# A change to a kernel

A Trainium2 kernel in Tile for eight cores. Each change is traced through the code before it is run; then its result is given, and at the end why.

## The inputs

From the reference program:

~~~python
kernel_name = 'mk_hybrid_d1_jaxref_r8_ecb210'
~~~

The reference program's inputs, by name, type and shape, before any split over the cores:

~~~text
L0_attn_a_x: bfloat16 [4, 1024, 128]
L0_attn_a_Wk: bfloat16 [128, 128]
L0_attn_a_Wq: bfloat16 [128, 128]
L0_attn_a_Wv: bfloat16 [128, 128]
L0_attn_a_Wo: bfloat16 [128, 128]
L0_attn_a_bo: bfloat16 [128]
L0_attn_a_kln_w: bfloat16 [8]
L0_attn_a_kln_b: bfloat16 [8]
L0_attn_a_qln_w: bfloat16 [8]
L0_attn_a_qln_b: bfloat16 [8]
L0_attn_b_ternary_factor_u: bfloat16 [1024, 128]
L0_attn_b_ternary_factor_v: bfloat16 [1024, 128]
L0_ffn_ln1_g: bfloat16 [128]
L0_ffn_ln1_b: bfloat16 [128]
L0_ffn_attn_w: bfloat16 [128, 128]
L0_ffn_ln2_g: bfloat16 [128]
L0_ffn_ln2_b: bfloat16 [128]
L0_ffn_gate_w: bfloat16 [8, 128]
L0_ffn_gate_proj: bfloat16 [8, 512, 128]
L0_ffn_up_proj: bfloat16 [8, 512, 128]
L0_ffn_down_proj: bfloat16 [8, 128, 512]
~~~

## The kernel

This version passes the check below. Parts that the changes do not touch are left out, as marked.

~~~python
from functools import partial as F_
from itertools import chain
import ml_dtypes
import numpy as np
import concourse.tile as tile
from concourse import bass, mybir
from concourse.kernels.custom_comms.operand import DstId, remote_transfer
from concourse.libnrt import (
    PhysicalAddress,
    get_dma_mask_from_physical,
    logical_to_physical_core_id,
)
F32 = mybir.dt.float32
BF = mybir.dt.bfloat16
HF = mybir.dt.float16
AF = mybir.ActivationFunctionType
ALU = mybir.AluOpType
AX = mybir.AxisListType
ET = mybir.EngineType
EPS = 1e-5
GROUPS = [list(range(8))]
SAFE = 75.0
def input_shard_spec():
    return {
        "L0_attn_a_x": (("core_a", "core_b"), None, None),
        "L0_attn_b_ternary_factor_u": ("hbm", None),
        "L0_attn_b_ternary_factor_v": ("hbm", None),
    }
# ... lines 29 to 46 left out
def kernel(tc, ins, outs):
    nc = tc.nc
    out = outs[0][:]
    W = {k[3:]: v[:] for k, v in ins.items()}
    x = W["attn_a_x"]
    pid = nc.partition_id()
    par = pid % 2
    cst, id32 = _consts()
    V, S, G, PE = nc.vector, nc.scalar, nc.gpsimd, nc.tensor
    from contextlib import ExitStack
    with ExitStack() as st:
        con = st.enter_context(tc.tile_pool(name="con", bufs=1))
        psF = st.enter_context(tc.tile_pool(name="psF", bufs=2, space=bass.MemoryType.PSUM))
        psV = st.enter_context(tc.tile_pool(name="psV", bufs=4, space=bass.MemoryType.PSUM))
        sm = st.enter_context(tc.tile_pool(name="sm", bufs=2))
        pd = st.enter_context(tc.tile_pool(name="pd", bufs=2, space=bass.MemoryType.DRAM))
        pstk = ExitStack()
        pf1 = pstk.enter_context(tc.tile_pool(name="pf", bufs=2))
        rst = ExitStack()
        raw = rst.enter_context(tc.tile_pool(name="raw", bufs=1))
        def vps(shape, dt=F32, nm="v"):
            return psV.tile(shape, dt, name=nm, tag="v")
        def fps(nm="f"):
            return psF.tile([128, 2, 512], F32, name=nm, tag="f")
        S.preload_act_table_set("natural_log_exp_and_others")
        xall = raw.tile([128, 8, 128], BF, name="xall")
        nc.sync.dma_start(out=xall[:, 0:4], in_=x[0, 0:512].rearrange("(n p) e -> p n e", p=128))
        nc.scalar.dma_start(out=xall[:, 4:8], in_=x[0, 512:1024].rearrange("(n p) e -> p n e", p=128))
        epst = con.tile([128, 1], F32, name="epst")
        mhalf = con.tile([128, 16], F32, name="mhalf")
        V.memset(epst[:], EPS)
        V.memset(mhalf[:], -0.5)
        LD = nc.sync.dma_start
        ident = con.tile([128, 128], BF, name="ident")
        LD(out=ident[:], in_=nc.inline_tensor(cst["ident"], name="c_ident")[:])
        identh = con.tile([128, 128], HF, name="identh")
        V.tensor_copy(out=identh[:], in_=ident[:])
        wqk = raw.tile([128, 2, 128], BF, name="wqk")
        LD(out=wqk[:, 1], in_=W["attn_a_Wk"])
        LD(out=wqk[:, 0], in_=W["attn_a_Wq"])
        hblk = raw.tile([128, 128], BF, name="hblk")
        LD(out=hblk[:], in_=nc.inline_tensor(cst["hblk"], name="c_hblk")[:])
        wv = raw.tile([128, 128], BF, name="wv")
        LD(out=wv[:], in_=W["attn_a_Wv"])
        hmask = raw.tile([128, 24], BF, name="hmask")
        LD(out=hmask[:], in_=nc.inline_tensor(cst["hmask"], name="c_hmask")[:])
        prm = raw.tile([128, 4, 8], BF, name="prm")
        for i, nm in enumerate(("qln_w", "qln_b", "kln_w", "kln_b")):
            LD(out=prm[:, i], in_=W["attn_a_" + nm].unsqueeze(0).broadcast_to([128, 8]))
        qkp = raw.tile([128, 4], F32, name="qkp")
        causal2 = raw.tile([128, 2, 64], BF, name="causal2")
        LD(out=causal2[:], in_=nc.inline_tensor(cst["causal"], name="c_causal")[:].rearrange("o p f -> p o f"))
        causal = raw.tile([128, 2, 32], BF, name="causal")
# ... lines 100 to 103 left out
        aw = raw.tile([128, 128], BF, name="aw")
        LD(out=aw[:], in_=W["ffn_attn_w"])
        gw = raw.tile([8, 128], BF, name="gw")
        LD(out=gw[:], in_=W["ffn_gate_w"])
        wgn = raw.tile([128, 32, 128], BF, name="wgn")
        wun = raw.tile([128, 32, 128], BF, name="wun")
        wdn = raw.tile([128, 8, 512], BF, name="wdn")
        lnp = con.tile([128, 4], BF, name="lnp")
        wo = raw.tile([128, 128], BF, name="wo")
        bo = raw.tile([128, 128], BF, name="bo")
        id32t = con.tile([128, 128], F32, name="id32t")
        xq = raw.tile([128, 2, 2, 128], BF, name="xq")
        xqv = x[0].rearrange("(m q p b) e -> p q m b e", m=2, q=128, p=2, b=2)
        for hf in range(2):
# ... lines 118 to 122 left out
            if hf == 0:
# ... lines 124 to 126 left out
                for i, nm in enumerate(("ln1_g", "ln1_b", "ln2_g", "ln2_b")):
                    LD(out=lnp[:, i : i + 1], in_=W["ffn_" + nm].unsqueeze(1))
                LD(
                    out=xq[:].rearrange("q m b e -> q m (b e)"),
                    in_=xqv[bass.ds(par, 1)].rearrange("o q m b e -> (o q) m (b e)"),
                )
        fu, fv = W["attn_b_ternary_factor_u"], W["attn_b_ternary_factor_v"]
        fun = con.tile([128, 4, 128], BF, name="fun")
        fvn = con.tile([128, 4, 128], BF, name="fvn")
        LD(out=fun[:], in_=fu.rearrange("(n p) e -> p n e", p=128))
        LD(out=fvn[:], in_=fv.rearrange("(n p) e -> p n e", p=128))
        lnp32 = con.tile([128, 4], F32, name="lnp32")
        xo = con.tile([128, 2, 2, 256], HF, name="xo")
        xr = [con.tile([128, 256], HF, name=f"xr{m}") for m in range(2)]
        gr = [con.tile([128, 256], HF, name=f"gr{m}") for m in range(2)]
        gs = [con.tile([128, 256], HF, name=f"gs{m}") for m in range(2)]
        orv = [con.tile([128, 8, 256], BF, name=f"orv{m}") for m in range(2)]
        omine = [con.tile([128, 256], BF, name=f"omine{m}") for m in range(2)]
        wgT = con.tile([128, 32, 128], HF, name="wgT")
        wuT = con.tile([128, 32, 128], HF, name="wuT")
        wdT = con.tile([128, 32, 128], HF, name="wdT")
        awT = con.tile([128, 128], HF, name="awT")
        gwT = con.tile([128, 8], F32, name="gwT")
        fuT = con.tile([128, 4, 128], HF, name="fuT")
        fvT = con.tile([128, 4, 128], HF, name="fvT")
        def prep_weights():
            tp = vps([128, 1024], BF)
            PE.transpose(tp[:, 0:128], aw[:], ident[:])
            PE.transpose(tp[:, 128:136], gw[:], ident[0:8, 0:8])
            V.tensor_copy(out=awT[:], in_=tp[:, 0:128])
            V.tensor_copy(out=gwT[:], in_=tp[:, 128:136])
            V.tensor_copy(out=lnp32[:], in_=lnp[:])
            yield
            wdnv = wdn[:].rearrange("h e (c i) -> h (e c) i", c=4)
            for o in range(4):
                for src, dst in ((wgn, wgT), (wun, wuT), (wdnv, wdT)):
                    tp = vps([128, 8, 128], BF)
                    for i in range(8):
                        PE.transpose(tp[:, i], src[:, 8 * o + i], ident[:])
                    V.tensor_copy(out=dst[:, 8 * o : 8 * o + 8], in_=tp[:])
                    yield
            tp = vps([128, 8, 128], BF)
            for i in range(4):
                PE.transpose(tp[:, i], fun[:, i], ident[:])
                PE.transpose(tp[:, 4 + i], fvn[:, i], ident[:])
            V.tensor_copy(out=fuT[:], in_=tp[:, 0:4])
            V.tensor_copy(out=fvT[:], in_=tp[:, 4:8])
            yield
        def bn(xt, nb, nm):
            s6 = sm.tile([128, nb, 6], F32, name="s6" + nm)
            mv = sm.tile([128, nb, 2], F32, name="mv" + nm)
            for i in range(nb):
                V.bn_stats(out=s6[:, i], in_=xt[:, i])
                V.bn_aggr(out=mv[:, i], in_=s6[:, i])
            return mv
        x1 = con.tile([128, 4, 128], F32, name="x1")
        x2 = con.tile([128, 4, 128], F32, name="x2")
        A = {}
        SC = float(1.0 / np.sqrt(8.0))
        def attn_setup(pa):
            wm = sm.tile([128, 32], F32, name="wm")
            V.tensor_reduce(
                out=wm[:], in_=wqk[:].rearrange("p a (h s) -> p (a h) s", s=8), axis=AX.X, op=ALU.add
            )
            A["wqkc"] = pa.tile([128, 2, 128], HF, name="wqkc")
            V.scalar_tensor_tensor(
                out=A["wqkc"][:].rearrange("p a (h s) -> p (a h) s", s=8),
                in0=wm[:].unsqueeze(2).broadcast_to([128, 32, 8]), scalar=-0.125,
                in1=wqk[:].rearrange("p a (h s) -> p (a h) s", s=8), op0=ALU.mult, op1=ALU.add,
            )
            pm = sm.tile([128, 4, 8], F32, name="pm")
            V.tensor_tensor(
                out=pm[:], in0=prm[:], in1=hmask[:, 16:24].unsqueeze(1).broadcast_to([128, 4, 8]), op=ALU.mult
            )
            V.tensor_reduce(out=qkp[:], in_=pm[:], axis=AX.X, op=ALU.add)
            A["wqm"] = sm.tile([128, 2, 16], F32, name="wqm")
            for a in range(2):
                V.tensor_tensor(
                    out=A["wqm"][:, a], in0=hmask[:, 0:16], in1=qkp[:, a : a + 1].broadcast_to([128, 16]), op=ALU.mult
                )
            A["kT"] = pa.tile([128, 1024], HF, name="kT")
            A["qm"] = pa.tile([128, 16, 2, 256], HF, name="qm")
            A["va"] = pa.tile([128, 8, 16, 9], BF, name="va")
            V.memset(A["va"][:, :, :, 8:9], 1.0)
            A["xb"] = pa.tile([128, 4, 128], F32, name="xb")
        def guard(pa):
            s2 = sm.tile([128, 4, 8], F32, name="g_s2")
            V.tensor_tensor(out=s2[:], in0=prm[:], in1=prm[:], op=ALU.mult)
            t = sm.tile([128, 4], F32, name="g_t")
            V.tensor_reduce(out=t[:, 0:2], in_=s2[:, 0:4:2], axis=AX.X, op=ALU.max)
            V.tensor_reduce(out=t[:, 2:4], in_=s2[:, 1:4:2], axis=AX.X, op=ALU.add)
            V.tensor_scalar(out=t[:, 0:2], in0=t[:, 0:2], scalar1=8.0, scalar2=None, op0=ALU.mult)
            half = sm.tile([128, 4], F32, name="g_half")
            V.memset(half[:], 0.5)
            G.tensor_tensor(out=t[:], in0=t[:], in1=half[:], op=ALU.pow)
            V.tensor_tensor(out=t[:, 0:2], in0=t[:, 0:2], in1=t[:, 2:4], op=ALU.add)
            V.tensor_tensor(out=t[:, 2:3], in0=t[:, 0:1], in1=t[:, 1:2], op=ALU.mult)
            V.tensor_scalar(
                out=t[:, 3:4], in0=t[:, 2:3], scalar1=SAFE * float(np.sqrt(8.0)), scalar2=None, op0=ALU.is_le
            )
            A["flag"] = pa.tile([128, 1], mybir.dt.int32, name="flag")
            V.tensor_scalar(out=A["flag"][:], in0=t[:, 3:4], scalar1=0.0, scalar2=None, op0=ALU.is_equal)
            A["x1s"] = pa.tile([128, 4, 128], F32, name="x1s")
            V.memset(A["x1s"][:], 0.0)
        def attn_true_max(pa):
            kT, qm, va = A["kT"], A["qm"], A["va"]
            mk = pa.tile([128, 2, 512], BF, name="mk_n")
            nc.sync.dma_start(
                out=mk[:].rearrange("p b k -> p (b k)"),
                in_=nc.inline_tensor(cst["cneg"], name="c_cneg")[:][bass.ds(par, 1)].rearrange("o p f -> p (o f)"),
            )
            ss = pa.tile([128, 1024], F32, name="ss")
            Ps = pa.tile([128, 1024], BF, name="Ps")
            PT = pa.tile([128, 8, 128], BF, name="PT")
            mx = pa.tile([128, 2], F32, name="mx")
            os_ = pa.tile([128, 128], HF, name="os")
            osT = pa.tile([128, 128], HF, name="osT")
            for m in range(2):
                nk = 512 * (m + 1)
                for b in range(2):
                    with tc.For_i(0, 16) as h:
                        sp = fps("sp")
                        for a in range(m + 1):
                            PE.matmul(
                                sp[:, a], lhsT=qm[:, bass.ds(h, 1), m, 128 * b : 128 * b + 128].rearrange("p o q -> p (o q)"),
                                rhs=kT[:, 512 * a : 512 * a + 512], start=True, stop=True,
                            )
                        V.tensor_tensor(out=ss[:, 512 * m : nk], in0=sp[:, m], in1=mk[:, b], op=ALU.add)
                        if m:
                            V.tensor_copy(out=ss[:, 0:512], in_=sp[:, 0])
                        V.tensor_reduce(out=mx[:, 0:1], in_=ss[:, 0:nk], axis=AX.X, op=ALU.max)
                        V.tensor_scalar(out=mx[:, 0:1], in0=mx[:, 0:1], scalar1=-SC, scalar2=None, op0=ALU.mult)
                        S.activation(Ps[:, 0:nk], ss[:, 0:nk], AF.Exp, scale=SC, bias=mx[:, 0:1])
                        tp = vps([128, 8, 128], BF)
                        for kb in range(nk // 128):
                            PE.transpose(tp[:, kb], Ps[:, 128 * kb : 128 * kb + 128], ident[:])
                        V.tensor_copy(out=PT[:, 0 : nk // 128], in_=tp[:, 0 : nk // 128])
                        av = vps([128, 9])
                        for kb in range(nk // 128):
                            PE.matmul(
                                av[:], lhsT=PT[:, kb], rhs=va[:, kb, bass.ds(h, 1)].rearrange("p o s -> p (o s)"),
                                start=(kb == 0), stop=(kb == nk // 128 - 1),
                            )
                        V.reciprocal(out=mx[:, 1:2], in_=av[:, 8:9])
                        V.tensor_scalar(
                            out=os_[:, bass.ds(h * 8, 8)], in0=av[:, 0:8], scalar1=mx[:, 1:2], scalar2=None, op0=ALU.mult
                        )
                    tp = vps([128, 128], HF)
                    PE.transpose(tp[:], os_[:], identh[:])
                    V.tensor_copy(out=osT[:], in_=tp[:])
                    po = vps([128, 128])
                    PE.matmul(po[:], lhsT=osT[:], rhs=wo[:], start=True, stop=True)
                    V.tensor_tensor(out=A["x1s"][:, 2 * m + b], in0=po[:], in1=A["xb"][:, 2 * m + b], op=ALU.add)
            V.memset(qm[:], 0.0)
        def attn_pro(pa, m):
            xm = xall[:, 4 * m : 4 * m + 4]
            mv = bn(xm, 4, "0")
            rs = sm.tile([128, 4], F32, name="rs0")
            S.activation(rs[:], mv[:, :, 1], AF.Ln, bias=epst[:])
            S.activation(rs[:], rs[:], AF.Exp, scale=-0.5)
            if m == 0:
                attn_setup(pa)
            yield
            xn = pa.tile([128, 4, 128], HF, name=f"xn{m}")
            tp = vps([128, 4, 128], HF)
            for i in range(4):
                V.tensor_scalar(
                    out=xn[:, i], in0=xm[:, i], scalar1=mv[:, i, 0:1], scalar2=rs[:, i : i + 1],
                    op0=ALU.subtract, op1=ALU.mult,
                )
                PE.transpose(tp[:, i], xn[:, i], identh[:])
            xnT = pa.tile([128, 512], HF, name=f"xnT{m}")
            V.tensor_copy(out=xnT[:], in_=tp[:].rearrange("p n e -> p (n e)"))
            yield
            kq = fps("kq")
            kqf = kq[:].rearrange("p a b -> p (a b)")[:, 0:768]
            xnqc = pa.tile([128, 256], HF, name=f"xnqc{m}")
            PE.matmul(kq[:, 0], lhsT=A["wqkc"][:, 1], rhs=xnT[:], start=True, stop=True)
            V.tensor_copy(
                out=xnqc[:].rearrange("e (b q) -> e b q", b=2),
                in_=xnT[:].rearrange("e (q p b) -> e p b q", q=128, p=2, b=2)[:, bass.ds(par, 1)].rearrange(
                    "e o b q -> e (o b) q"
                ),
            )
            PE.matmul(kq[:, 1, 0:256], lhsT=A["wqkc"][:, 0], rhs=xnqc[:], start=True, stop=True)
            sq = pa.tile([128, 768], HF, name=f"sq{m}")
            S.activation(sq[:], kqf, AF.Square, scale=0.25)
            yield
            lv = pa.tile([128, 768], F32, name=f"lv{m}")
            for lo, hi in ((0, 512), (512, 768)):
                vp = vps([128, hi - lo], F32, "vp")
                PE.matmul(vp[:], lhsT=hblk[:], rhs=sq[:, lo:hi], start=True, stop=True)
                S.activation(lv[:, lo:hi], vp[:], AF.Ln, bias=epst[:])
            S.activation(lv[:], lv[:], AF.Exp, scale=-0.5)
            yield
            vv = vps([128, 4, 128])
            for i in range(4):
                PE.matmul(vv[:, i], lhsT=xnT[:, 128 * i : 128 * i + 128], rhs=wv[:], start=True, stop=True)
            V.tensor_copy(
                out=A["va"][:, 4 * m : 4 * m + 4, :, 0:8], in_=vv[:].rearrange("p n (h s) -> p n h s", s=8)
            )
            yield
            z = pa.tile([128, 768], HF, name=f"z{m}")
            V.tensor_tensor(out=z[:], in0=kqf, in1=lv[:], op=ALU.mult)
            V.tensor_scalar(
                out=A["kT"][:, 512 * m : 512 * m + 512], in0=z[:, 0:512], scalar1=qkp[:, 2:3], scalar2=qkp[:, 3:4],
                op0=ALU.mult, op1=ALU.add,
            )
            for j in range(16):
                (G if j >= 10 else V).tensor_scalar(
                    out=A["qm"][:, j, m], in0=z[:, 512:768], scalar1=A["wqm"][:, 0, j : j + 1],
                    scalar2=A["wqm"][:, 1, j : j + 1], op0=ALU.mult, op1=ALU.add,
                )
            G.tensor_tensor(
                out=A["xb"][:, 2 * m : 2 * m + 2], in0=xq[:, m],
                in1=bo[:].unsqueeze(1).broadcast_to([128, 2, 128]), op=ALU.add,
            )
            yield
        def attn_scores(pp, m):
            kT, qm, va = A["kT"], A["qm"], A["va"]
            av = vps([128, 2, 16, 16], F32, "av")
            first = True
            prev = None
            def do_av(kb, Pv):
                nonlocal first
                for h in range(16):
                    for b in range(2):
                        PE.matmul(
                            av[:, b, h, 0:9], lhsT=Pv[:, h, b], rhs=va[:, kb, h], start=first,
                            stop=(kb == 4 * m + 3), skip_group_check=True,
                        )
                        first = False
            for kb in range(4 * m + 4):
                kd = kb - 4 * m
                qlo = 32 * kd if kd > 0 else 0
                n = 128 - qlo
                P = pp.tile([128, 32, 128], BF, name="P")
                if qlo:
                    G.memzero(P[:, :, 0:qlo])
                nh = 4 if kd <= 1 else 8
                for hp in range(16 // nh):
                    sc = fps("sc")
                    w = nh * n
                    for a in range(2):
                        for hh in range(nh // 2):
                            h = nh * hp + a * (nh // 2) + hh
                            PE.matmul(
                                sc[:, a, hh * 2 * n : (hh + 1) * 2 * n].rearrange("p (b q) -> p b q", b=2),
                                lhsT=kT[:, 128 * kb : 128 * kb + 128],
                                rhs=qm[:, h, m].rearrange("p (b q) -> p b q", b=2)[:, :, qlo:128],
                                start=True, stop=True, skip_group_check=True,
                            )
                    S.activation(
                        P[:, 2 * nh * hp : 2 * nh * (hp + 1), qlo:128].rearrange("p (a c) q -> p a c q", a=2),
                        sc[:, :, 0:w].rearrange("p a (c q) -> p a c q", q=n),
                        AF.Exp, scale=SC,
                    )
                if kd >= 0:
                    reg = P[:].rearrange("p (h b) q -> p h b q", b=2)[:, :, :, qlo : qlo + 32]
                    V.tensor_tensor(
                        out=reg, in0=reg, in1=causal[:].unsqueeze(1).broadcast_to([128, 16, 2, 32]), op=ALU.mult
                    )
                if prev:
                    do_av(*prev)
                prev = (kb, P[:].rearrange("p (h b) q -> p h b q", b=2))
                yield
            do_av(*prev)
            A["av"] = av
            yield
        def attn_tail(m):
            av = A["av"]
            rc = sm.tile([128, 2, 16], F32, name="rc")
            V.reciprocal(out=rc[:], in_=av[:, :, :, 8])
            o = sm.tile([128, 2, 128], HF, name="o")
            V.tensor_tensor(
                out=o[:].rearrange("p b (h s) -> p b h s", s=8), in0=av[:, :, :, 0:8],
                in1=rc[:].unsqueeze(3).broadcast_to([128, 2, 16, 8]), op=ALU.mult,
            )
            yield
            tp = vps([128, 2, 128], HF)
            for b in range(2):
                PE.transpose(tp[:, b], o[:, b], identh[:])
            oT = sm.tile([128, 2, 128], HF, name="oT")
            V.tensor_copy(out=oT[:], in_=tp[:])
            yield
            po = vps([128, 2, 128])
            for b in range(2):
                PE.matmul(po[:, b], lhsT=oT[:, b], rhs=wo[:], start=True, stop=True)
            V.tensor_tensor(
                out=x1[:, 2 * m : 2 * m + 2], in0=po[:], in1=A["xb"][:, 2 * m : 2 * m + 2], op=ALU.add
            )
            V.copy_predicated(
                out=x1[:, 2 * m : 2 * m + 2].rearrange("p n e -> p (n e)"),
                mask=A["flag"][:].broadcast_to([128, 256]),
                data=A["x1s"][:, 2 * m : 2 * m + 2].rearrange("p n e -> p (n e)"),
            )
            yield
        def rstd(out_, in_, n, act_rs):
            if act_rs:
                S.activation(out_, in_, AF.Ln)
                S.activation(out_, out_, AF.Exp, scale=-0.5)
            else:
                with tc.high_priority():
                    G.tensor_tensor(out=out_, in0=in_, in1=mhalf[:, 0:n], op=ALU.pow)
        def ffn_pro(pf, xt, R, use_exp=False, act_rs=False):
            mv = bn(xt, 2, "f")
            vv = sm.tile([128, 2, 2], F32, name="vv")
            V.tensor_scalar(out=vv[:, 0], in0=mv[:, :, 1], scalar1=EPS, scalar2=None, op0=ALU.add)
            V.tensor_scalar(
                out=vv[:, 1], in0=mv[:, :, 1], scalar1=1.0 + EPS, scalar2=EPS * EPS, op0=ALU.mult, op1=ALU.add
            )
            rr = sm.tile([128, 2, 2], F32, name="rr")
# ... lines 439 to 441 left out
            y = pf.tile([128, 2, 128], F32, name="y")
            l1 = pf.tile([128, 2, 128], HF, name="l1")
# ... lines 444 to 457 left out
            l1T = pf.tile([128, 2, 128], HF, name="l1T")
# ... lines 459 to 464 left out
            h = pf.tile([128, 2, 128], F32, name="h")
            V.tensor_tensor(out=h[:], in0=hp[:], in1=y[:], op=ALU.add)
            R["acc"] = pf.tile([128, 2, 128], F32, name="acc")
            G.tensor_tensor(out=R["acc"][:], in0=h[:], in1=xt, op=ALU.add)
            mv2 = bn(h, 2, "g")
            r2 = sm.tile([128, 2], F32, name="r2")
# ... lines 471 to 474 left out
            t0 = pf.tile([128, 2, 128], F32, name="t0")
# ... lines 476 to 484 left out
            tT = R["tT"] = pf.tile([128, 256], HF, name="tT")
            tT32 = pf.tile([128, 256], F32, name="tT32")
# ... lines 487 to 498 left out
            lg = sm.tile([128, 2, 8], F32, name="lg")
            V.tensor_copy(out=lg[:], in_=lp[:])
            top = sm.tile([128, 2, 8], F32, name="top")
            for i in range(2):
                V.max(out=top[:, i], in_=lg[:, i])
            s12 = sm.tile([128, 2, 1], F32, name="s12")
            V.tensor_tensor(out=s12[:], in0=top[:, :, 0:1], in1=top[:, :, 1:2], op=ALU.add)
            cw = R["cw"] = sm.tile([128, 2, 8], F32, name="cw")
# ... lines 507 to 509 left out
            mk = sm.tile([128, 2, 8], F32, name="mk")
# ... lines 511 to 520 left out
        def ffn_both(pf, R, xouts, need, done):
            items = [(m, e) for m in range(2) for e in range(8)]
            st_g, st_a = {}, {}
            def gate(m, e):
                if e == 0:
                    need(m)
                gp = fps("g")
                gv = gp[:].rearrange("p a f -> p (a f)").rearrange("p (c n) -> p c n", n=256)
                for c in range(4):
                    PE.matmul(gv[:, c], lhsT=wgT[:, 4 * e + c], rhs=R[m]["tT"][:], start=True, stop=True)
                sg = st_g[m, e] = pf.tile([128, 4, 256], HF, name="sg", bufs=3)
                S.activation(sg[:], gv, AF.Silu)
            def up_(m, e):
                act = st_a[m, e] = pf.tile([128, 4, 256], HF, name="act", bufs=3)
                for c0 in (0, 2):
                    up = vps([128, 2, 256])
                    for c in range(2):
                        PE.matmul(up[:, c], lhsT=wuT[:, 4 * e + c0 + c], rhs=R[m]["tT"][:], start=True, stop=True)
                    V.tensor_tensor(out=act[:, c0 : c0 + 2], in0=up[:], in1=st_g[m, e][:, c0 : c0 + 2], op=ALU.mult)
            def down(m, e):
                act, cw, acc = st_a[m, e], R[m]["cw"], R[m]["acc"]
                op = vps([128, 2, 128], F32, "op")
                for i in range(2):
                    for c in range(4):
                        PE.matmul(
                            op[:, i], lhsT=act[:, c, 128 * i : 128 * i + 128], rhs=wdT[:, 4 * e + c],
                            start=(c == 0), stop=(c == 3), skip_group_check=True,
                        )
                if e >= 6:
                    for i in range(2):
                        V.scalar_tensor_tensor(
                            out=xouts[m][:, i] if e == 7 else acc[:, i], in0=op[:, i], scalar=cw[:, i, e : e + 1],
                            in1=acc[:, i], op0=ALU.mult, op1=ALU.add,
                        )
                    if e == 7:
                        done(m)
                else:
                    oe = pf.tile([128, 2, 128], F32, name="oe", bufs=3)
                    for i in range(2):
                        S.mul(oe[:, i], op[:, i], cw[:, i, e : e + 1])
                    G.tensor_tensor(out=acc[:], in0=acc[:], in1=oe[:], op=ALU.add)
            gate(*items[0])
            yield
            for k, it in enumerate(items):
                if k + 1 < len(items):
                    gate(*items[k + 1])
                yield
                up_(*it)
                yield
                if k:
                    down(*items[k - 1])
                yield
            down(*items[-1])
            yield
        def mix(main, *others):
            for _ in main:
                for o in others:
                    next(o, None)
            for o in others:
                for _ in o:
                    pass
        def spread(g, n):
            for _ in g:
                for _ in range(n):
                    yield
        def wait_(n, g):
            for _ in range(n):
                yield
            yield from g
        def mix2(main, *others):
            for _ in main:
                for o in others:
                    next(o, None)
        def run(g):
            for _ in g:
                pass
        def b_pro(cc, xt, m):
            xm = xt[:, 2 * m : 2 * m + 2]
            mv = bn(xm, 2, "b")
            rb = sm.tile([128, 2], F32, name="rb")
            V.tensor_scalar(out=rb[:], in0=mv[:, :, 1], scalar1=EPS, scalar2=None, op0=ALU.add)
            with tc.high_priority():
                G.tensor_tensor(out=rb[:], in0=rb[:], in1=mhalf[:, 0:2], op=ALU.pow)
            yield
            xn = sm.tile([128, 2, 128], HF, name="xnb")
            for i in range(2):
                V.tensor_scalar(
                    out=xn[:, i], in0=xm[:, i], scalar1=mv[:, i, 0:1], scalar2=rb[:, i : i + 1],
                    op0=ALU.subtract, op1=ALU.mult,
                )
            yield
            tp = vps([128, 2, 128], HF)
            for i in range(2):
                PE.transpose(tp[:, i], xn[:, i], identh[:])
            V.tensor_copy(out=xo[:, m, 0], in_=tp[:].rearrange("p n e -> p (n e)"))
            send(cc, m, xr[m], xo[:, m, 0])
            yield
        Gsb = con.tile([128, 8, 128], F32, name="Gsb")
        def attn_b(pb, pb2, pq, cc, xt):
            xf = xo[:].rearrange("p m a f -> p (m a f)")
            live = {}
            def prep_a(cp, nm, lo, hi):
                if lo == 0:
                    live[nm, cp] = pb2.tile([128, 1024], HF, name=nm)
                wt = fuT if nm == "uT" else fvT
                ps = vps([128, hi - lo])
                PE.matmul(ps[:], lhsT=wt[:, cp], rhs=xf[:, lo:hi], start=True, stop=True)
                dst = live[nm, cp][:, lo:hi]
                if nm == "vT":
                    S.copy(dst, ps[:])
                else:
                    V.tensor_copy(out=dst, in_=ps[:])
            def prep_v(cp):
                vT = live["vT", cp]
                v1 = pb.tile([128, 8, 128], HF, name="v1")
# ... lines 636 to 641 left out
                vr = pb2.tile([128, 4, 8, 128], HF, name="vr")
                live["vr", cp] = vr
                vd = pd.tile([128, 1024], HF, name="vd")
# ... lines 645 to 650 left out
            def prep_u(cp):
                uT = live["uT", cp]
                ut = pb2.tile([128, 8, 128], HF, name="ut")
                live["ut", cp] = ut
                tp = vps([128, 8, 128], HF)
                for i in range(8):
                    PE.transpose(tp[:, i], uT[:, 128 * i : 128 * i + 128], identh[:])
                V.tensor_copy(out=ut[:], in_=tp[:])
            def f_mm(cp, sb, th):
                if ("qt", cp) not in live:
                    live["qt", cp] = pb2.tile([128, 2, 8, 2, 512], HF, name="qt")
                qh = live["qh", cp, sb, th] = pq.tile([128, 2, 512], HF, name="qh")
# ... lines 663 to 671 left out
            def f_tr(cp, sb, th):
                V.transpose(
                    out=live["qt", cp][:, th, sb].rearrange("p c f -> p (c f)").bitcast(F32),
                    in_=live["qh", cp, sb, th][:].rearrange("p c f -> p (c f)").bitcast(F32),
                )
            def v2_step(cp, th, s0, s1):
# ... lines 678 to 688 left out
                if ("v2s", cp) not in live:
                    live["v2s", cp] = pb2.tile([128, 2, 512], HF, name="v2s")
# ... lines 691 to 693 left out
            def v1_step(cp, q):
# ... lines 695 to 698 left out
                for Jr in range(2 * q, 2 * q + 2):
                    J = Jr
# ... lines 701 to 710 left out
                if q == 7:
                    v1s = pb.tile([128, 8, 4, 32], HF, name="v1s")
# ... lines 713 to 717 left out
            OWN, PEER = (0, 1, 4, 5), (2, 3, 6, 7)
            def proj(cp, blocks, dst, add=None):
                v1s, v2s = live["v1s", cp], live["v2s", cp]
                nb_ = len(blocks)
# ... lines 722 to 737 left out
            def proj_all(cp, own):
                d = Gsb[:, 0:4] if own else Gsb[:, 4:8]
                proj(cp, OWN if own else PEER, d, (xt[:] if own else None) if cp == 0 else d)
            def proj_last(m):
                sl = slice(4 + 2 * m, 6 + 2 * m)
                proj(3, PEER[2 * m : 2 * m + 2], gs[m][:].rearrange("p (n e) -> p n e", n=2), Gsb[:, sl])
                send(cc, 2 + m, gr[m], gs[m][:])
                d = Gsb[:, 2 * m : 2 * m + 2]
                proj(3, OWN[2 * m : 2 * m + 2], d, d)
            pend = []
            def steps(*ss):
                for t_ in ss:
                    f_mm(*t_)
                    pend.append(F_(f_tr, *t_))
            with tc.manual_schedule(engines={ET.PE, ET.DVE}):
# ... lines 753 to 777 left out
                for cp in range(4):
                    pv, nx = cp - 1, cp + 1
                    P = [[] for _ in range(8)]
# ... lines 781 to 811 left out
                proj_last(1)
        def send(cc, slot, dst, src):
            for arm in tc.SwitchCoreId([ET.Pool], n=512):
                node = arm.node_id_4
# ... lines 816 to 821 left out
                cc.remote_dma_fused(
                    [
                        remote_transfer(
                            dst_ids=[DstId(rid=pa_.rid, pnc=pa_.pnc)], dma_engine_mask=mask,
                            remote_sem=cc.sems[slot].sem, src=src, dst=dst[:],
                        )
                    ]
                )
            cc.wait_inc(cc.sems[slot], 16, acquire=[dst[:]])
        ov = out.rearrange("t (m q p b) e -> m q t (p b e)", m=2, q=128, p=2, b=2)
        def finish(cc, m, xm):
            V.tensor_copy(out=omine[m][:], in_=xm.rearrange("p n e -> p (n e)"))
            cc.remote_dma_broadcast_einops(orv[m][:], omine[m][:], remote_sem=cc.sems[4 + m], repeat="R p f -> S p R f")
        def store(cc, m):
            cc.wait_inc(cc.sems[4 + m], 16, acquire=[orv[m][:]])
            nc.sync.dma_start(
                out=ov[m], in_=orv[m][:].rearrange("q (t p) f -> q t (p f)", p=2)
            )
        shared = [t[:] for t in xr + gr + orv]
        with tc.collective(replica_groups=GROUPS, shared_outs=shared, sems=6) as cc:
            pf = pf1
            R = [{}, {}]
            pa = rst.enter_context(tc.tile_pool(name="pa", bufs=1))
            pp = rst.enter_context(tc.tile_pool(name="pp", bufs=4))
            pw = prep_weights()
            ap0, ap1 = attn_pro(pa, 0), attn_pro(pa, 1)
            next(ap0)
            mix(ap0, ap1)
            guard(pa)
            unsafe = nc.values_load(A["flag"][0:1, 0:1], min_val=0, max_val=1)
            with tc.If(unsafe > 0):
                attn_true_max(pa)
            mix2(attn_scores(pp, 0), pw)
            fp0 = chain(attn_tail(0), ffn_pro(pf, x1[:, 0:2], R[0], use_exp=True))
            mix2(attn_scores(pp, 1), fp0, fp0, pw, fp0, fp0)
            run(pw)
            run(fp0)
            with tc.manual_schedule(engines={ET.PE, ET.DVE}):
                ch = chain(attn_tail(1), ffn_pro(pf, x1[:, 2:4], R[1]))
                bq = []
                def need(m):
                    if m:
                        run(ch)
                def done(m):
                    if m == 0:
                        bq.append(spread(b_pro(cc, x2, 0), 3))
                mo = ffn_both(pf, R, [x2[:, 0:2], x2[:, 2:4]], need, done)
                for k, _ in enumerate(mo):
                    if k >= 2:
                        next(ch, None)
                    if bq:
                        next(bq[0], None)
                run(bq[0])
            rst.close()
            pstk.close()
            with tc.tile_pool(name="pb", bufs=1) as pb, tc.tile_pool(name="pb2", bufs=2) as pb2, tc.tile_pool(name="pq", bufs=16) as pq:
                attn_b(pb, pb2, pq, cc, x2)
            with tc.tile_pool(name="pf2", bufs=2) as pf:
                R = [{}, {}]
                x3, x4 = x1, x2
                def x3_(m):
                    V.tensor_tensor(
                        out=x3[:, 2 * m : 2 * m + 2], in0=gr[m][:].rearrange("p (n e) -> p n e", n=2),
                        in1=Gsb[:, 2 * m : 2 * m + 2], op=ALU.add,
                    )
                    yield
                with tc.manual_schedule(engines={ET.PE, ET.DVE}):
                    run(x3_(0))
                    run(ffn_pro(pf, x3[:, 0:2], R[0]))
                    ch = chain(x3_(1), ffn_pro(pf, x3[:, 2:4], R[1]))
                    def need(m):
                        if m:
                            run(ch)
                    def done(m):
                        finish(cc, m, x4[:, 2 * m : 2 * m + 2])
# ... lines 897 to 901 left out
~~~

## The check

Each version is built for the chip and then run in the instruction-level simulator with its race detector on. The run must end, and the outputs must be finite and agree with the reference within bounds. A version can fail by a data race, a semaphore race, a deadlock, NaN or inf, wrong values, a read of memory that it has not written, or a refusal by the build. The simulator fills memory that was never written with NaN and refuses most reads of bytes that still belong to an earlier tile. Tile gives a tile its slot at its first write; tiles of one tag take their slots in the order in which the code first writes them, while other ready work may be reordered; a deadlock over slots is found when the kernel is built.

## Change 1, to the kernel above

~~~diff
--- before.py
+++ after.py
@@ -149,7 +149,7 @@
         gwT = con.tile([128, 8], F32, name="gwT")
         fuT = con.tile([128, 4, 128], HF, name="fuT")
         fvT = con.tile([128, 4, 128], HF, name="fvT")
-        def prep_weights():
+        def prep_small():
             tp = vps([128, 1024], BF)
             PE.transpose(tp[:, 0:128], aw[:], ident[:])
             PE.transpose(tp[:, 128:136], gw[:], ident[0:8, 0:8])
@@ -157,18 +157,24 @@
             V.tensor_copy(out=gwT[:], in_=tp[:, 128:136])
             V.tensor_copy(out=lnp32[:], in_=lnp[:])
             yield
+        def prep_weights(lo, hi):
             wdnv = wdn[:].rearrange("h e (c i) -> h (e c) i", c=4)
-            for o in range(4):
+            for o in range(lo, hi):
                 for src, dst in ((wgn, wgT), (wun, wuT), (wdnv, wdT)):
                     tp = vps([128, 8, 128], BF)
                     for i in range(8):
                         PE.transpose(tp[:, i], src[:, 8 * o + i], ident[:])
+                        if i == 3:
+                            yield
                     V.tensor_copy(out=dst[:, 8 * o : 8 * o + 8], in_=tp[:])
                     yield
+        def prep_b():
             tp = vps([128, 8, 128], BF)
             for i in range(4):
                 PE.transpose(tp[:, i], fun[:, i], ident[:])
                 PE.transpose(tp[:, 4 + i], fvn[:, i], ident[:])
+                if i == 1:
+                    yield
             V.tensor_copy(out=fuT[:], in_=tp[:, 0:4])
             V.tensor_copy(out=fvT[:], in_=tp[:, 4:8])
             yield
@@ -177,6 +183,7 @@
             mv = sm.tile([128, nb, 2], F32, name="mv" + nm)
             for i in range(nb):
                 V.bn_stats(out=s6[:, i], in_=xt[:, i])
+            for i in range(nb):
                 V.bn_aggr(out=mv[:, i], in_=s6[:, i])
             return mv
         x1 = con.tile([128, 4, 128], F32, name="x1")
@@ -215,19 +222,15 @@
             t = sm.tile([128, 4], F32, name="g_t")
             V.tensor_reduce(out=t[:, 0:2], in_=s2[:, 0:4:2], axis=AX.X, op=ALU.max)
             V.tensor_reduce(out=t[:, 2:4], in_=s2[:, 1:4:2], axis=AX.X, op=ALU.add)
-            V.tensor_scalar(out=t[:, 0:2], in0=t[:, 0:2], scalar1=8.0, scalar2=None, op0=ALU.mult)
-            half = sm.tile([128, 4], F32, name="g_half")
-            V.memset(half[:], 0.5)
-            G.tensor_tensor(out=t[:], in0=t[:], in1=half[:], op=ALU.pow)
-            V.tensor_tensor(out=t[:, 0:2], in0=t[:, 0:2], in1=t[:, 2:4], op=ALU.add)
+            V.scalar_tensor_tensor(
+                out=t[:, 0:2], in0=t[:, 0:2], scalar=8.0, in1=t[:, 2:4], op0=ALU.mult, op1=ALU.add
+            )
             V.tensor_tensor(out=t[:, 2:3], in0=t[:, 0:1], in1=t[:, 1:2], op=ALU.mult)
-            V.tensor_scalar(
-                out=t[:, 3:4], in0=t[:, 2:3], scalar1=SAFE * float(np.sqrt(8.0)), scalar2=None, op0=ALU.is_le
-            )
+            V.tensor_scalar(out=t[:, 3:4], in0=t[:, 2:3], scalar1=SAFE * SAFE * 2.0, scalar2=None, op0=ALU.is_le)
             A["flag"] = pa.tile([128, 1], mybir.dt.int32, name="flag")
             V.tensor_scalar(out=A["flag"][:], in0=t[:, 3:4], scalar1=0.0, scalar2=None, op0=ALU.is_equal)
-            A["x1s"] = pa.tile([128, 4, 128], F32, name="x1s")
-            V.memset(A["x1s"][:], 0.0)
+            A["os"] = pa.tile([128, 4, 128], HF, name="os")
+            G.memset(A["os"][:], 0.0)
         def attn_true_max(pa):
             kT, qm, va = A["kT"], A["qm"], A["va"]
             mk = pa.tile([128, 2, 512], BF, name="mk_n")
@@ -239,8 +242,6 @@
             Ps = pa.tile([128, 1024], BF, name="Ps")
             PT = pa.tile([128, 8, 128], BF, name="PT")
             mx = pa.tile([128, 2], F32, name="mx")
-            os_ = pa.tile([128, 128], HF, name="os")
-            osT = pa.tile([128, 128], HF, name="osT")
             for m in range(2):
                 nk = 512 * (m + 1)
                 for b in range(2):
@@ -269,15 +270,9 @@
                             )
                         V.reciprocal(out=mx[:, 1:2], in_=av[:, 8:9])
                         V.tensor_scalar(
-                            out=os_[:, bass.ds(h * 8, 8)], in0=av[:, 0:8], scalar1=mx[:, 1:2], scalar2=None, op0=ALU.mult
+                            out=A["os"][:, 2 * m + b, bass.ds(h * 8, 8)], in0=av[:, 0:8], scalar1=mx[:, 1:2], scalar2=None, op0=ALU.mult
                         )
-                    tp = vps([128, 128], HF)
-                    PE.transpose(tp[:], os_[:], identh[:])
-                    V.tensor_copy(out=osT[:], in_=tp[:])
-                    po = vps([128, 128])
-                    PE.matmul(po[:], lhsT=osT[:], rhs=wo[:], start=True, stop=True)
-                    V.tensor_tensor(out=A["x1s"][:, 2 * m + b], in0=po[:], in1=A["xb"][:, 2 * m + b], op=ALU.add)
-            V.memset(qm[:], 0.0)
+            V.memset(A["wqm"][:], 0.0)
         def attn_pro(pa, m):
             xm = xall[:, 4 * m : 4 * m + 4]
             mv = bn(xm, 4, "0")
@@ -300,15 +295,14 @@
             yield
             kq = fps("kq")
             kqf = kq[:].rearrange("p a b -> p (a b)")[:, 0:768]
-            xnqc = pa.tile([128, 256], HF, name=f"xnqc{m}")
             PE.matmul(kq[:, 0], lhsT=A["wqkc"][:, 1], rhs=xnT[:], start=True, stop=True)
-            V.tensor_copy(
-                out=xnqc[:].rearrange("e (b q) -> e b q", b=2),
-                in_=xnT[:].rearrange("e (q p b) -> e p b q", q=128, p=2, b=2)[:, bass.ds(par, 1)].rearrange(
+            PE.matmul(
+                kq[:, 1, 0:256].rearrange("e (b q) -> e b q", b=2), lhsT=A["wqkc"][:, 0],
+                rhs=xnT[:].rearrange("e (q p b) -> e p b q", q=128, p=2, b=2)[:, bass.ds(par, 1)].rearrange(
                     "e o b q -> e (o b) q"
                 ),
-            )
-            PE.matmul(kq[:, 1, 0:256], lhsT=A["wqkc"][:, 0], rhs=xnqc[:], start=True, stop=True)
+                start=True, stop=True,
+            )
             sq = pa.tile([128, 768], HF, name=f"sq{m}")
             S.activation(sq[:], kqf, AF.Square, scale=0.25)
             yield
@@ -325,7 +319,10 @@
             V.tensor_copy(
                 out=A["va"][:, 4 * m : 4 * m + 4, :, 0:8], in_=vv[:].rearrange("p n (h s) -> p n h s", s=8)
             )
-            yield
+            A["fin", m] = (kqf, lv)
+            yield
+        def attn_fin(pa, m):
+            kqf, lv = A["fin", m]
             z = pa.tile([128, 768], HF, name=f"z{m}")
             V.tensor_tensor(out=z[:], in0=kqf, in1=lv[:], op=ALU.mult)
             V.tensor_scalar(
@@ -337,64 +334,70 @@
                     out=A["qm"][:, j, m], in0=z[:, 512:768], scalar1=A["wqm"][:, 0, j : j + 1],
                     scalar2=A["wqm"][:, 1, j : j + 1], op0=ALU.mult, op1=ALU.add,
                 )
-            G.tensor_tensor(
-                out=A["xb"][:, 2 * m : 2 * m + 2], in0=xq[:, m],
-                in1=bo[:].unsqueeze(1).broadcast_to([128, 2, 128]), op=ALU.add,
-            )
-            yield
-        def attn_scores(pp, m):
+        def resid():
+            for m in range(2):
+                G.tensor_tensor(
+                    out=A["xb"][:, 2 * m : 2 * m + 2], in0=xq[:, m],
+                    in1=bo[:].unsqueeze(1).broadcast_to([128, 2, 128]), op=ALU.add,
+                )
+        def attn_scores(pp, fill):
             kT, qm, va = A["kT"], A["qm"], A["va"]
-            av = vps([128, 2, 16, 16], F32, "av")
-            first = True
-            prev = None
-            def do_av(kb, Pv):
-                nonlocal first
-                for h in range(16):
+            avs = []
+            todo = []
+            started = set()
+            def do_av(m, kb, Pv, c):
+                av = A["av", m]
+                for h in range(4 * c, 4 * c + 4):
                     for b in range(2):
                         PE.matmul(
-                            av[:, b, h, 0:9], lhsT=Pv[:, h, b], rhs=va[:, kb, h], start=first,
+                            av[:, b, h, 0:9], lhsT=Pv[:, h, b], rhs=va[:, kb, h], start=m not in started,
                             stop=(kb == 4 * m + 3), skip_group_check=True,
                         )
-                        first = False
-            for kb in range(4 * m + 4):
-                kd = kb - 4 * m
-                qlo = 32 * kd if kd > 0 else 0
-                n = 128 - qlo
-                P = pp.tile([128, 32, 128], BF, name="P")
-                if qlo:
-                    G.memzero(P[:, :, 0:qlo])
-                nh = 4 if kd <= 1 else 8
-                for hp in range(16 // nh):
-                    sc = fps("sc")
-                    w = nh * n
-                    for a in range(2):
-                        for hh in range(nh // 2):
-                            h = nh * hp + a * (nh // 2) + hh
-                            PE.matmul(
-                                sc[:, a, hh * 2 * n : (hh + 1) * 2 * n].rearrange("p (b q) -> p b q", b=2),
-                                lhsT=kT[:, 128 * kb : 128 * kb + 128],
-                                rhs=qm[:, h, m].rearrange("p (b q) -> p b q", b=2)[:, :, qlo:128],
-                                start=True, stop=True, skip_group_check=True,
-                            )
-                    S.activation(
-                        P[:, 2 * nh * hp : 2 * nh * (hp + 1), qlo:128].rearrange("p (a c) q -> p a c q", a=2),
-                        sc[:, :, 0:w].rearrange("p a (c q) -> p a c q", q=n),
-                        AF.Exp, scale=SC,
-                    )
-                if kd >= 0:
-                    reg = P[:].rearrange("p (h b) q -> p h b q", b=2)[:, :, :, qlo : qlo + 32]
-                    V.tensor_tensor(
-                        out=reg, in0=reg, in1=causal[:].unsqueeze(1).broadcast_to([128, 16, 2, 32]), op=ALU.mult
-                    )
-                if prev:
-                    do_av(*prev)
-                prev = (kb, P[:].rearrange("p (h b) q -> p h b q", b=2))
-                yield
-            do_av(*prev)
-            A["av"] = av
-            yield
+                        started.add(m)
+            slot = 0
+            for m in range(2):
+                A["av", m] = vps([128, 2, 16, 16], F32, "av")
+                for kb in range(4 * m + 4):
+                    kd = kb - 4 * m
+                    qlo = 32 * kd if kd > 0 else 0
+                    n = 128 - qlo
+                    P = pp.tile([128, 32, 128], BF, name="P")
+                    if qlo:
+                        G.memzero(P[:, :, 0:qlo])
+                    nh = 4 if kd <= 1 else 8
+                    for hp in range(16 // nh):
+                        sc = fps("sc")
+                        w = nh * n
+                        for a in range(2):
+                            for hh in range(nh // 2):
+                                h = nh * hp + a * (nh // 2) + hh
+                                PE.matmul(
+                                    sc[:, a, hh * 2 * n : (hh + 1) * 2 * n].rearrange("p (b q) -> p b q", b=2),
+                                    lhsT=kT[:, 128 * kb : 128 * kb + 128],
+                                    rhs=qm[:, h, m].rearrange("p (b q) -> p b q", b=2)[:, :, qlo:128],
+                                    start=True, stop=True, skip_group_check=True,
+                                )
+                        S.activation(
+                            P[:, 2 * nh * hp : 2 * nh * (hp + 1), qlo:128].rearrange("p (a c) q -> p a c q", a=2),
+                            sc[:, :, 0:w].rearrange("p a (c q) -> p a c q", q=n),
+                            AF.Exp, scale=SC,
+                        )
+                        slot += 1
+                        for _ in range(nh // 4):
+                            if todo and todo[0][0] <= slot - 2:
+                                todo.pop(0)[1]()
+                        fill(m, kb, hp)
+                    if kd >= 0:
+                        reg = P[:].rearrange("p (h b) q -> p h b q", b=2)[:, :, :, qlo : qlo + 32]
+                        V.tensor_tensor(
+                            out=reg, in0=reg, in1=causal[:].unsqueeze(1).broadcast_to([128, 16, 2, 32]), op=ALU.mult
+                        )
+                    Pv = P[:].rearrange("p (h b) q -> p h b q", b=2)
+                    todo += [(slot, F_(do_av, m, kb, Pv, c)) for c in range(4)]
+            for _, f in todo:
+                f()
         def attn_tail(m):
-            av = A["av"]
+            av = A["av", m]
             rc = sm.tile([128, 2, 16], F32, name="rc")
             V.reciprocal(out=rc[:], in_=av[:, :, :, 8])
             o = sm.tile([128, 2, 128], HF, name="o")
@@ -402,6 +405,10 @@
                 out=o[:].rearrange("p b (h s) -> p b h s", s=8), in0=av[:, :, :, 0:8],
                 in1=rc[:].unsqueeze(3).broadcast_to([128, 2, 16, 8]), op=ALU.mult,
             )
+            V.copy_predicated(
+                out=o[:].rearrange("p b e -> p (b e)"), mask=A["flag"][:].broadcast_to([128, 256]),
+                data=A["os"][:, 2 * m : 2 * m + 2].rearrange("p b e -> p (b e)"),
+            )
             yield
             tp = vps([128, 2, 128], HF)
             for b in range(2):
@@ -414,11 +421,6 @@
                 PE.matmul(po[:, b], lhsT=oT[:, b], rhs=wo[:], start=True, stop=True)
             V.tensor_tensor(
                 out=x1[:, 2 * m : 2 * m + 2], in0=po[:], in1=A["xb"][:, 2 * m : 2 * m + 2], op=ALU.add
-            )
-            V.copy_predicated(
-                out=x1[:, 2 * m : 2 * m + 2].rearrange("p n e -> p (n e)"),
-                mask=A["flag"][:].broadcast_to([128, 256]),
-                data=A["x1s"][:, 2 * m : 2 * m + 2].rearrange("p n e -> p (n e)"),
             )
             yield
         def rstd(out_, in_, n, act_rs):
@@ -843,20 +845,31 @@
             R = [{}, {}]
             pa = rst.enter_context(tc.tile_pool(name="pa", bufs=1))
             pp = rst.enter_context(tc.tile_pool(name="pp", bufs=4))
-            pw = prep_weights()
             ap0, ap1 = attn_pro(pa, 0), attn_pro(pa, 1)
             next(ap0)
+            guard(pa)
             mix(ap0, ap1)
-            guard(pa)
             unsafe = nc.values_load(A["flag"][0:1, 0:1], min_val=0, max_val=1)
             with tc.If(unsafe > 0):
+                attn_fin(pa, 0)
+                attn_fin(pa, 1)
                 attn_true_max(pa)
-            mix2(attn_scores(pp, 0), pw)
-            fp0 = chain(attn_tail(0), ffn_pro(pf, x1[:, 0:2], R[0], use_exp=True))
-            mix2(attn_scores(pp, 1), fp0, fp0, pw, fp0, fp0)
-            run(pw)
-            run(fp0)
             with tc.manual_schedule(engines={ET.PE, ET.DVE}):
+                attn_fin(pa, 0)
+                attn_fin(pa, 1)
+                resid()
+                pw = chain(prep_weights(0, 2), prep_small())
+                fp0 = chain(attn_tail(0), ffn_pro(pf, x1[:, 0:2], R[0], use_exp=True))
+                def fill(m, kb, hp):
+                    if m == 0 and kb == 0 or m == 1 and (kb < 4 and hp % 2 or kb in (4, 5)):
+                        next(pw, None)
+                    if m == 1 and kb >= 2:
+                        next(fp0, None)
+                attn_scores(pp, fill)
+                run(pw)
+                run(fp0)
+            with tc.manual_schedule(engines={ET.PE, ET.DVE}):
+                pw = chain(prep_weights(2, 4), prep_b())
                 ch = chain(attn_tail(1), ffn_pro(pf, x1[:, 2:4], R[1]))
                 bq = []
                 def need(m):
@@ -867,8 +880,9 @@
                         bq.append(spread(b_pro(cc, x2, 0), 3))
                 mo = ffn_both(pf, R, [x2[:, 0:2], x2[:, 2:4]], need, done)
                 for k, _ in enumerate(mo):
-                    if k >= 2:
-                        next(ch, None)
+                    next(ch, None)
+                    if k % 3:
+                        next(pw, None)
                     if bq:
                         next(bq[0], None)
                 run(bq[0])
~~~

### Trace

1. The hunks, in order.
   - `prep_weights` is split into `prep_small`, `prep_weights(lo, hi)` and `prep_b`. Extra yields fall between transposes into a "v" PSUM tile.
   - `bn` runs all its `bn_stats`, then all its `bn_aggr`.
   - `guard` drops the square roots and uses the bound `SAFE * SAFE * 2.0`. `x1s` is replaced by `A["os"]` [128,4,128] HF, zeroed on GpSimd.
   - `attn_true_max` writes `A["os"]`, loses its projection, and clears `A["wqm"]` instead of `qm`.
   - `attn_pro` drops `xnqc`, and the query matmul reads a strided `xnT` slice. Its ending saves `A["fin", m] = (kqf, lv)`.
   - `attn_fin` (new) reads `kqf` and writes `z`, `kT` and `qm`. `resid` writes `xb`.
   - `attn_scores` covers both m with a `todo` queue, `A["av", m]` and `fill`.
   - `attn_tail` selects `A["os"]` into `o` before the projection.
   - Driver: `guard` runs before `mix`, `attn_fin` is called inside the `If` and again after it, and preparation is spread over two manual schedules.

2. `guard`. With a² = 8·max w² and b² = sum of squared biases, the old test was (a+b)(c+d) ≤ SAFE·√8. Since (a+b)² ≤ 2(a²+b²), the new product P gives ((a+b)(c+d))² ≤ 4P. P ≤ 2·SAFE² then implies 4P ≤ 8·SAFE², the square of the old bound. The new test is stricter or equal, so the safe path stays safe. `prm` is loaded before either position, and `pa` is open.

3. `bn`. Each `bn_aggr` still reads `s6[:, i]` after the `bn_stats` that wrote it. No index changes.

4. Query matmul. `rhs` is [128,2,128] with b step 1 and q step 4 over `xnT`. Its output is `kq[:, 1, 0:256]` viewed as [128,2,128], inside one bank. N is 256, and the partition axis is dim 0. The selected order (b, q) equals what the removed copy stored in `xnqc`, so the values agree.

5. Clearing `wqm`. With `wqm` zero, the second `attn_fin` writes `qm = z*0 + 0 = 0`, so the scores are 0 and exp is 1. This matches the purpose of the former `V.memset(qm[:], 0.0)`. The `wqm` tag is allocated once, so it still holds its slot at that time.

6. PSUM held by `attn_pro`. `psF` has `bufs=2`, and `fps` gives every tile `tag="f"`, two banks each. In `mix(ap0, ap1)` both generators execute `kq = fps("kq")`, making kq0 and kq1. Formerly the last part of `attn_pro` consumed `kqf` (`in0=kqf`) within `mix`, so both tiles were free before the `If`. Now that read lies in `attn_fin`. After `mix`, kq0 and kq1 occupy both slots of tag "f" with readers still to come. Between allocation and `attn_fin`, `attn_pro` itself needs only "v" tiles in its printed lines, so `mix` can finish.

7. Next allocation of tag "f". Inside `with tc.If(unsafe > 0):` the order is `attn_fin(pa, 0)`, `attn_fin(pa, 1)`, `attn_true_max(pa)`. The last executes `sp = fps("sp")` and writes it with `PE.matmul(sp[:, a], ...)`. This is the third tile of a tag with two slots. Question: is kq0 finished by then? The in-branch `attn_fin` reads it, but after the `If` the manual schedule calls `attn_fin(pa, 0)` again, with `kqf, lv = A["fin", m]` naming the same kq0. The same holds for kq1.

8. The cycle. kq0's slot frees only after all its accessors, including `V.tensor_tensor(out=z[:], in0=kqf, in1=lv[:], op=ALU.mult)` after the `If`. The first write of `sp` needs that slot, or kq1's, which has the same later reader. Could the later `attn_fin` be moved ahead? The `If` is scheduled as one unit and outside instructions cannot be interleaved with it. Moving it before the whole branch is also barred: its read of `kqf` is the first write of the second `z0` or `z1`, and each of those tags has one slot in `pa` (`bufs=1`), which the in-branch `attn_fin` takes first. So `sp` waits for the second `attn_fin`, and that waits for the branch. The flag's run-time value is irrelevant, because the branch is scheduled either way. No third "f" slot exists: 2×2 banks for "f" plus four for "v" make the eight banks the Trainium skill's PSUM page gives.

9. Other slot uses. The second `z0` and `z1` in `pa` (`bufs=1`) wait only for their in-branch readers, which precede them, so those close. `sc` in `attn_scores` comes after the final `attn_fin` and would find free "f" slots.

10. `attn_scores`, m = 0. Slots run 1–4 (kb 0), 5–8 (kb 1), 9–10, 11–12. kb 0's four parts enter with slot 4 and pop at 6, 7, 8 and 9. kb 1's enter at 8 and pop at 10, 10, 11, 11. kb 2's pop at 12, 12, 13, 14, and kb 3's at 15, 16, 17, 18. `attn_tail(0)` starts in kb = 2 of m = 1, slot 21, so av0 is complete. The first av1 write is at slot 19 with `start=True` in its own bank, so it clears no bits of av0.

11. `fill`. pw gets 4 advances in m 0, then 2 per kb for kb 0–3 of m 1: 12 in all, exactly `prep_weights(0, 2)`. Advance 13 runs `prep_small` at kb 4, hp 0. fp0 has had 8 advances by then: 3 for `attn_tail(0)` and up to 5 parts of `ffn_pro`. Whether one of these reads `awT` or `lnp32` too early depends on `ffn_pro`, partly left out, so this stays open.

12. The later preparation. Per three yields of `ffn_both`, pw advances twice. Gate (0,4) follows ten yields (k 0–9), with 6 advances, which completes `wgT`, `wuT` and `wdT` for o = 2. Gate (0,6) follows sixteen, with 10 advances, and `wgT` for o = 3 needs 8. Both orders hold.

13. Weighing. Step 8 holds on every schedule and is met while slots are assigned at build: tag "f" has two slots, both pinned by tiles read after the `If`, and a third tile is demanded inside it. Step 11 is only possible, on unseen lines. The forecast is a slot deadlock found by the build.

Verdict before the run: it deadlocks (chance of passing: 6 in 100).

### Result

The version deadlocked.

~~~text
concourse.bass_interp.DeadlockException: Deadlock detected!
Tile sp_399 (needed by I-387, BassTileLoopBlock from kernel.py::248) is waiting for a slot of tag 'f' of pool 'psF' (bufs=2); all of that tag's slots are held by kq_278, kq_303.
If the tiles on a line above must be live at the same time, raise bufs= for their tag or give some of them another tag.
Core 0, ins I-418, BassTileLoopBlock from kernel.py::248 deadlocked waiting for instruction I-403, InstTensorScalarPtr from kernel.py::259 to complete in instruction I-418
Core 0, ins I-418, BassTileLoopBlock from kernel.py::248 deadlocked waiting for instruction I-416, InstReciprocal from kernel.py::271 to complete in instruction I-418
Core 0, ins I-418, BassTileLoopBlock from kernel.py::248 deadlocked waiting for instruction I-413, InstMatmult from kernel.py::267 to complete in instruction I-418
Core 0, ins I-418, BassTileLoopBlock from kernel.py::248 deadlocked waiting for instruction I-410, InstTensorCopy from kernel.py::264 to complete in instruction I-418
Core 0, ins I-418, BassTileLoopBlock from kernel.py::248 deadlocked waiting for instruction I-407, InstMatmult from kernel.py::263 to complete in instruction I-418
Core 0, ins I-418, BassTileLoopBlock from kernel.py::248 deadlocked waiting for instruction I-404, InstActivation from kernel.py::260 to complete in instruction I-418
Core 0, ins I-418, BassTileLoopBlock from kernel.py::248 deadlocked waiting for instruction I-401, InstTensorTensor from kernel.py::255 to complete in instruction I-418
Core 0, ins I-418, BassTileLoopBlock from kernel.py::248 deadlocked waiting for instruction I-414, InstMatmult from kernel.py::267 to complete in instruction I-418
Core 0, ins I-418, BassTileLoopBlock from kernel.py::248 deadlocked waiting for instruction I-417, InstTensorScalarPtr from kernel.py::272 to complete in instruction I-418
Core 0, ins I-418, BassTileLoopBlock from kernels/tile_own_d263fee1
~~~

## Trying a fix

Step 8 found this: `sp_399`, needed by loop I-387, is its `sp`; `kq_278` and `kq_303`, holding both 'f' slots, are its kq0 and kq1. The I-418 lines name the blocked loop's instructions; the last is cut. Tag 'v' can supply the banks. Step 11's open order is closed too.

~~~diff
--- before.py
+++ after.py
@@ -247,13 +247,13 @@
                 for b in range(2):
                     with tc.For_i(0, 16) as h:
-                        sp = fps("sp")
+                        sp = [vps([128, 512], F32, "sp") for _ in range(m + 1)]
                         for a in range(m + 1):
                             PE.matmul(
-                                sp[:, a], lhsT=qm[:, bass.ds(h, 1), m, 128 * b : 128 * b + 128].rearrange("p o q -> p (o q)"),
+                                sp[a][:], lhsT=qm[:, bass.ds(h, 1), m, 128 * b : 128 * b + 128].rearrange("p o q -> p (o q)"),
                                 rhs=kT[:, 512 * a : 512 * a + 512], start=True, stop=True,
                             )
-                        V.tensor_tensor(out=ss[:, 512 * m : nk], in0=sp[:, m], in1=mk[:, b], op=ALU.add)
+                        V.tensor_tensor(out=ss[:, 512 * m : nk], in0=sp[m][:], in1=mk[:, b], op=ALU.add)
                         if m:
-                            V.tensor_copy(out=ss[:, 0:512], in_=sp[:, 0])
+                            V.tensor_copy(out=ss[:, 0:512], in_=sp[0][:])
                         V.tensor_reduce(out=mx[:, 0:1], in_=ss[:, 0:nk], axis=AX.X, op=ALU.max)
                         V.tensor_scalar(out=mx[:, 0:1], in0=mx[:, 0:1], scalar1=-SC, scalar2=None, op0=ALU.mult)
@@ -859,5 +859,5 @@
                 attn_fin(pa, 1)
                 resid()
-                pw = chain(prep_weights(0, 2), prep_small())
+                pw = chain(prep_small(), prep_weights(0, 2))
                 fp0 = chain(attn_tail(0), ffn_pro(pf, x1[:, 0:2], R[0], use_exp=True))
                 def fill(m, kb, hp):
~~~

The branch takes no 'f' slot now. Its loop needs at most four 'v' tiles, two `sp` plus `tp` and `av`, and tag 'v' has four, none pinned by `attn_pro`. `prep_small` precedes every part of `fp0`, and the twelve weight advances end at kb 4. The half-filled weight tile is held longer beside both `av` tiles; left-out `ffn_pro` lines may likely need two more 'v' slots, which still fits. Chance of passing: 77 in 100.

The patched version passed the check.

The run confirms that the build ends and the check passes, though not on a chip. The patch cures the slot fault and keeps the change. The flag's value is not printed, so the pass does not show that the rewritten branch was executed. What it gives up is room: at m = 1 one loop pass can fill all four "v" slots. The `prep_small` hunk was not tested alone, and the forecast's two slots for `ffn_pro` were guessed at left-out lines. "Held longer beside both `av` tiles" is false: the longest hold, slots 4 to 14, ends before av1 starts at 19.

## Why change 1 failed

The deciding rule is Tile's release rule: a slot frees only after its tile's last accessor. An `If` is one scheduling unit, so an accessor behind it that depends on the branch cannot free a slot for a tile inside it. Before the change the same `sp` line was safe, because `attn_pro` itself read `kqf`, and `mix` ended both uses before the `If`.

On a chip. The build stops while the instructions are being ordered, so no program exists and nothing reaches a chip.

The trace in hindsight. Steps 6 to 8 decided it, and the message confirms both holders and the waiter. Recounted: 2×2 + 4 = 8 banks, pops at slots 6 to 18, first av1 write at slot 19, 12 advances for `prep_weights(0, 2)`, and 6 and 10 advances before gates (0,4) and (0,6). Step 11's doubt about `awT` and `lnp32` rested on `ffn_pro`, partly left out. The deadlock does not settle it, since the build stopped first. The patched version runs `prep_small()` before `prep_weights(0, 2)`, so the thirteenth advance, at kb 4, hp 0, now ends the weights. That hunk touches no "f" tile; it removes the doubt without testing it.

To carry over. When a tile's last read is moved past a conditional block and depends on that block, take its slot off its tag's count. The tiles of that tag that must be live at once inside the block have at least to fit in the slots that remain, whether or not the branch would be taken at run time.
